# A change to a kernel

A Trainium2 kernel in raw Bass. Each change is traced through the code before it is run; then its result is given, and at the end why.

## The inputs

From the reference program:

~~~python
kernel_name = 'mk_gnn_preln_d4_gnn_r8_104db3'
~~~

The reference program's inputs, by name, type and shape:

~~~text
x: float32 [6250, 128]
src: int32 [106250]
dst: int32 [106250]
edge_weight: float32 [106250]
L0_gnn_Wq: float32 [128, 128]
L0_gnn_bq: float32 [128]
L0_gnn_Wk: float32 [128, 128]
L0_gnn_bk: float32 [128]
L0_gnn_Wv: float32 [128, 128]
L0_gnn_bv: float32 [128]
L0_gnn_Ws: float32 [128, 128]
L0_gnn_bs: float32 [128]
L0_gnn_Wg: float32 [384, 1]
L0_gnn_bg: float32 [1]
L0_gnn_gamma: float32 [128]
L0_gnn_beta: float32 [128]
L0_gnn_alpha: float32 []
L1_gnn_mlp_w1: float32 [256, 64]
L1_gnn_mlp_b1: float32 [64]
L1_gnn_mlp_w2: float32 [64, 1]
L1_gnn_mlp_b2: float32 [1]
L1_gnn_conv_w: float32 [128, 128]
L1_gnn_conv_b: float32 [128]
L2_gnn_W1: float32 [128, 128]
L2_gnn_b1: float32 [128]
L2_gnn_W2: float32 [128, 128]
L2_gnn_b2: float32 [128]
L3_gnn_W: float32 [4, 128, 32]
L3_gnn_a_l: float32 [4, 32, 1]
L3_gnn_a_r: float32 [4, 32, 1]
L3_gnn_bias: float32 [128]
~~~

## The kernel

This version passes the check below. Parts that the changes do not touch are left out, as marked.

~~~python
import concourse.bass as bass
from concourse import mybir
from contextlib import ExitStack
fp32 = mybir.dt.float32
bf16 = mybir.dt.bfloat16
i32 = mybir.dt.int32
ALU = mybir.AluOpType
ACT = mybir.ActivationFunctionType
AX = mybir.AxisListType.X
P = 128
N = 6250
E = 106250
F = 128
H = 4
D = F // H
NB = -(-N // P)
NTAIL = N - (NB - 1) * P
NPAD = NB * P
# ... lines 19 to 23 left out
ROWS = NPAD + P
GB = 7
GROUPS = NB // GB
# ... lines 27 to 30 left out
SCALE = 1.0 / float(D) ** 0.5
assert NB % GB == 0 and T % CH == 0 and BATCHES % 2 == 0
class Chain:
    def __init__(self, eng, sem, start=0):
        self.eng, self.sem, self.start, self.n = eng, sem, start, 0
    def link(self, ins):
        self.n += 1
        ins.then_inc(self.sem, 1)
        self.eng.wait_ge(self.sem, self.start + self.n)
class Phase(ExitStack):
    def __init__(self, nc):
        super().__init__()
        self.nc, self.sems = nc, []
    def __exit__(self, *exc):
        if self.sems and exc[0] is None:
            self.nc.clear_and_free_semaphores(self.sems)
            self.nc.all_engine_barrier()
        return super().__exit__(*exc)
def gnn_kernel(nc, a, out):
    ctx = ExitStack()
    def sb(name, shape, dt=fp32, where=None):
        return (where or ctx).enter_context(nc.sbuf_tensor(name, shape, dt))
    def ps(where, name, shape):
        return where.enter_context(nc.psum_tensor(name, shape, fp32))
    def sem(where, name):
        s = nc.alloc_semaphore(name)
        where.sems.append(s)
        return s
# ... lines 59 to 61 left out
    tab_ax = dram("tab_ax", [ROWS, F // 2 + F])
# ... lines 63 to 68 left out
    with ctx:
        x_nat = sb("x_nat", [P, NB, F])
        keep = sb("keep", [P, NB, F])
        acc = sb("acc", [P, ROWS])
# ... lines 73 to 77 left out
        ident = sb("ident", [P, P])
        dinv = sb("dinv", [P, 2 * NB])
        w_of = {k: sb("w_" + k, [P, n]) for k, n in (("gate", 2 * F), ("gcn", F), ("mid", F), ("gat", F + 2 * H))}
        b_gate = sb("b_gate", [P, 2 * F])
        wgs = sb("wgs", [P, F])
        wgc = sb("wgc", [P, 1])
# ... lines 84 to 86 left out
        row_of = {k: sb("r_" + k, [P, F]) for k in ("gamma", "beta", "gcn", "mid", "gat", "out", "mlp")}
        col = sb("col", [P, 3])
        near, near_stack = {}, {}
# ... lines 90 to 148 left out
                def _(ae):
                    for to, of in loads[:len(loads) // 2 - 1:-1]:
                        ae.dma_start(to, of).then_inc(s_ld, 16)
                    ae.wait_ge(s_zero, 1)
                    for k, name in enumerate(("L3_gnn_a_l", "L3_gnn_a_r")):
                        for h in range(H):
                            ae.dma_start(att[h * D:(h + 1) * D, k * H + h:k * H + h + 1], a[name][h]).then_inc(s_att, 16)
                    for t in tabs:
                        ae.dma_start(t[NPAD:ROWS, :], zero[:, 0:t.shape[1]]).then_inc(s_pad, 16)
# ... lines 158 to 186 left out
                def _(pool):
                    nc.gpsimd.iota(iota[:], [[1, P]], base=0, channel_multiplier=0,
                                   allow_small_or_imprecise_dtypes=True).then_inc(s_io, 1)
                    nc.gpsimd.iota(minus_p[:], [[0, 1]], base=0, channel_multiplier=-1,
                                   allow_small_or_imprecise_dtypes=True)
                    nc.gpsimd.iota(minus_q[:], [[0, 1]], base=-P, channel_multiplier=-1,
                                   allow_small_or_imprecise_dtypes=True)
                    nc.gpsimd.memset(ident[:], 0.0).then_inc(s_io, 1)
                    pool.wait_ge(s_io, 2)
                    nc.gpsimd.affine_select(out=ident[:], in_=ident[:], compare_op=ALU.not_equal, fill=1.0,
                                            base=0, pattern=[[-1, P]], channel_multiplier=1).then_inc(s_io, 1)
# ... lines 198 to 233 left out
                def _(pe):
                    pe.wait_ge(s_ld, 16 * len(loads))
                    pe.wait_ge(s_io, 3)
                    nc.tensor.transpose(pW[:, 0, :], w_of["gat"][:, 0:F], ident[:]).then_inc(s_gatT, 1)
                    pe.wait_ge(s_gatc, 1)
                    pe.wait_ge(s_att, 16 * 2 * H)
                    nc.tensor.matmul(pW[:, 1, 0:2 * H], gatT[:], att[:], start=True, stop=True).then_inc(s_wa, 1)
        def edge_pass():
            RW, WW, v0 = F // 2 + F, F // 2, F // 2
            RB, LB = 4, 3
# ... lines 244 to 305 left out
                    def _(pool):
                        for n in range(BATCHES):
                            b = n % RB
                            if n >= RB:
                                pool.wait_ge(s_pre, n - RB + 1)
                                pool.wait_ge(s_spill[b], 16 * (n // RB))
                            for u in range(TB):
                                t = n * TB + u
                                nc.gpsimd.indirect_dma_start(
                                    rows[:, b, u, :], None, tab_ax,
                                    bass.IndirectOffsetOnAxis(src_idx[:, t:t + 1], 0)).then_inc(s_rows[b], 16)
# ... lines 317 to 440 left out
        def attend(layer):
# ... lines 442 to 445 left out
            G = 4
# ... lines 447 to 449 left out
            R = {0: LAG + 2, 3: LAG + 9}[layer]
            LB = 3
            LOAD = 8
            FAR = 16
            with Phase(nc) as cx:
# ... lines 455 to 480 left out
                pA = ps(cx, L + "pA", [P, 2, G, P])
# ... lines 482 to 519 left out
                with nc.Block() as block:
# ... lines 521 to 541 left out
                    def _(pool):
                        for g in range(NG):
                            if g >= R:
                                pool.wait_ge(s_wrow, g - R + 1)
                            for u in range(G):
                                t = g * G + u
                                nc.gpsimd.indirect_dma_start(
                                    rows[:, g % R, u, :], None, table,
                                    bass.IndirectOffsetOnAxis(src_idx[:, t:t + 1], 0)).then_inc(s_rows[g % R], 16)
# ... lines 551 to 602 left out
                    def _(act_e):
# ... lines 604 to 614 left out
                        def one_hot(g):
                            if g >= 2:
                                act_e.wait_ge(s_sum, g - 1)
                            for u in range(G):
                                t = g * G + u
                                last = nc.scalar.activation(hotA[:, g % 2, u, :], iota[:], ACT.Square, scale=-1.0,
                                                            bias=local[:, t:t + 1])
# ... lines 622 to 640 left out
                    def _(dve):
# ... lines 642 to 730 left out
                        def add(g, u):
                            n = added(g - 1) if g else 1
                            at = ats[g * G % LOAD:g * G % LOAD + G]
# ... lines 734 to 753 left out
                        if layer == 3:
                            of = near["e"][:].rearrange("p (b h) -> p b h", h=H)
# ... lines 756 to 766 left out
                        for s in range(STEPS):
# ... lines 768 to 770 left out
                            if g >= 0 and g * G % LOAD == 0:
                                _, ats = nc.values_load_multi_w_load_instructions(
# ... lines 773 to 794 left out
        def weighted_sums(name):
            with Phase(nc) as cx:
                L = name + "_"
                RB, LB, SB = 3, 4, 3
# ... lines 799 to 810 left out
                pA = ps(cx, L + "pA", [P, SB, TB, P])
# ... lines 812 to 824 left out
                s_scaled = sem(cx, L + "s_scaled")
                with nc.Block() as block:
                    @block.sync
                    def _(sp):
                        def load_line(n):
                            if n >= LB:
                                sp.wait_ge(s_lo, n - LB + 1)
                            sp.dma_start(line[:, n % LB, :], bass.AP(tensor=src_lo.tensor, offset=n * (TB * P),
                                                                     ap=[[0, P], [1, TB * P]])).then_inc(s_line[n % LB], 16)
                        for n in range(LB - 1):
                            load_line(n)
                        for n in range(BATCHES):
                            if n >= RB:
                                sp.wait_ge(s_wrow, n - RB + 1)
                            sp.dma_start(rows[:, n % RB], spill[:, n * TB:(n + 1) * TB, :]).then_inc(s_rows[n % RB], 16)
                            if n + LB - 1 < BATCHES:
                                load_line(n + LB - 1)
                    @block.gpsimd
                    def _(pool):
# ... lines 844 to 858 left out
                    def _(pe):
# ... lines 860 to 887 left out
                    def _(act_e):
                        for n in range(BATCHES):
                            b = n % SB
                            if n >= SB:
                                act_e.wait_ge(s_sum, n - SB + 1)
                            for u in range(TB):
                                t = n * TB + u
                                last = nc.scalar.activation(hot[:, b, u, :], iota[:], ACT.Square, scale=-1.0,
                                                            bias=local[:, t:t + 1])
                            last.then_inc(s_square, 1)
                            act_e.wait_ge(s_square, n + 1)
                            nc.scalar.activation(hot[:, b], hot[:, b], ACT.Relu, scale=-1.0, bias=one[:]
                                                 ).then_inc(s_hot, 1)
                    @block.vector
                    def _(dve):
# ... lines 903 to 943 left out
                        for n in range(BATCHES + 3):
                            if n >= 3:
                                _, at = nc.values_load_multi_w_load_instructions(
# ... lines 947 to 957 left out
        def convolve(name):
            G, HOTS, R, LOAD = 4, 4, 8, 16
# ... lines 960 to 978 left out
            with Phase(nc) as cx:
# ... lines 980 to 983 left out
                turned = sb(L + "turned", [P, G * P], fp32, cx)
# ... lines 985 to 991 left out
                pA = ps(cx, L + "pA", [P, HOTS, G, P])
# ... lines 993 to 1011 left out
                with nc.Block() as block:
                    @block.sync
                    def _(sp):
                        def lines(k):
                            if k >= 1:
                                sp.wait_ge(s_code, k)
                            for to, of in ((lo, src_lo), (hi1, src_hi)):
                                sp.dma_start(to[:], bass.AP(tensor=of.tensor, offset=X0 + k * G * P,
                                                            ap=[[0, P], [1, G * P]])).then_inc(s_lines, 16)
                        lines(0)
                        for k in range(1, XG):
                            lines(k)
                    @block.gpsimd
                    def _(pool):
                        for g in range(NF):
                            if g >= R:
                                pool.wait_ge(s_sum, place["f", g - R] + 1)
                            for u in range(G):
                                t = g * G + u
                                nc.gpsimd.indirect_dma_start(
                                    rows[:, g % R, u, :], None, tab_row,
                                    bass.IndirectOffsetOnAxis(src_idx[:, t:t + 1], 0)).then_inc(s_rows[g % R], 16)
                    @block.scalar
                    def _(ae):
# ... lines 1036 to 1046 left out
                        for i in range(GROUPS):
                            of = keep[:, i * GB:(i + 1) * GB, :]
# ... lines 1049 to 1057 left out
                    def _(pe):
# ... lines 1059 to 1076 left out
                        for q, (kind, g) in enumerate(order):
# ... lines 1078 to 1085 left out
                            if kind == "f":
                                pe.wait_ge(s_rows[g % R], 16 * G * (g // R + 1))
                                of = rows[:, g % R]
                            else:
                                pe.wait_ge(s_x, g + 1)
                                of = rows_x[:, g % 2]
# ... lines 1092 to 1096 left out
                    def _(dve):
# ... lines 1098 to 1118 left out
                        def split(i):
                            of = keep[:, i * GB:(i + 1) * GB, :]
# ... lines 1121 to 1134 left out
                        done = 1
                        for q, (kind, g) in enumerate(order):
# ... lines 1137 to 1139 left out
                            if kind != "f":
                                _, at_x = nc.values_load_multi_w_load_instructions(
                                    base[0:1, t0:t0 + G], engines=[dve.engine], min_val=0, max_val=N,
                                    skip_runtime_bounds_check_because="base holds nodes")
                            elif t0 % LOAD == 0:
                                _, ats = nc.values_load_multi_w_load_instructions(
# ... lines 1146 to 1151 left out
                            for u in range(G):
                                at = ats[(t0 + u) % LOAD] if kind == "f" else at_x[u]
                                dve.wait_ge(s_add, done)
                                nc.vector.tensor_tensor(acc[:, bass.ds(at, P)], acc[:, bass.ds(at, P)],
                                                        pA[:, q % HOTS, u, :], ALU.add).then_inc(s_add, 1)
# ... lines 1157 to 1159 left out
        def node_phase(kind):
# ... lines 1161 to 1165 left out
            SW = {"in": 2 * F, "gate": F // 2 + F, "gat": F + H}.get(kind, 1)
# ... lines 1167 to 1170 left out
            RING = 4
            with Phase(nc) as cx:
                L = kind + "_"
                hb = sb(L + "hb", [P, 2, GB, F], fp32, cx)
                tmp = sb(L + "tmp", [P, GB, F], fp32, cx)
                hT = sb(L + "hT", [P, GB * P], fp32, cx)
                stats = sb(L + "stats", [P, GB, 6], fp32, cx)
                mv = sb(L + "mv", [P, GB, 2], fp32, cx)
                rss = sb(L + "rss", [P, 2, GB], fp32, cx)
                nbs = sb(L + "nbs", [P, 2, GB], fp32, cx)
                spacer = sb(L + "spacer", [P, 1], fp32, cx)
                slab = sb(L + "slab", [P, 2, GB, SW], fp32, cx)
                pA = ps(cx, L + "pA", [P, GB + 1, P])
                pH = ps(cx, L + "pH", [P, 8, P])
                pG = ps(cx, L + "pG", [P, RING, 4 * F])
                s_c = sem(cx, L + "s_c")
                s_sums = sem(cx, L + "s_sums")
                s_read = sem(cx, L + "s_read")
                s_var = sem(cx, L + "s_var")
                s_std = sem(cx, L + "s_std")
                s_nb = sem(cx, L + "s_nb")
                s_h = sem(cx, L + "s_h")
                s_ht = sem(cx, L + "s_ht")
                s_hT = sem(cx, L + "s_hT")
                s_mm = sem(cx, L + "s_mm")
                s_evd = sem(cx, L + "s_evd")
                s_eva = sem(cx, L + "s_eva")
                s_st = [sem(cx, L + f"s_st{b}") for b in range(2)]
                s_x = sem(cx, L + "s_x")
                if kind == "gate":
                    tm2 = sb(L + "tm2", [P, GB, F], fp32, cx)
                    gskip = sb(L + "gskip", [P, 2, GB, F], fp32, cx)
                    zskip = sb(L + "zskip", [P, GB], fp32, cx)
# ... lines 1204 to 1206 left out
                    s_skip = sem(cx, L + "s_skip")
                    s_z = sem(cx, L + "s_z")
                    s_gate = sem(cx, L + "s_gate")
                    s_var1 = sem(cx, L + "s_var1")
                    s_std1 = sem(cx, L + "s_std1")
                    s_nb1 = sem(cx, L + "s_nb1")
                    s_n1 = sem(cx, L + "s_n1")
                    s_scaled = sem(cx, L + "s_scaled")
                    s_affine = sem(cx, L + "s_affine")
                def of_group(v, g):
                    return v[:, g * GB:(g + 1) * GB, :]
                def rows_of(table, g, c0, c1):
                    return of_group(table[0:NPAD, c0:c1].rearrange("(b p) c -> p b c", p=P), g)
# ... lines 1220 to 1222 left out
                with nc.Block() as block:
                    @block.sync
                    def _(sp):
                        for g in range(GROUPS):
                            b = g % 2
                            if kind == "out":
# ... lines 1229 to 1231 left out
                                sp.dma_start(out[g * GB * P:end * P, :].rearrange("(b p) f -> p b f", p=P),
                                             x_nat[:, g * GB:end, :]).then_inc(s_st[b], 16)
                                if last:
                                    sp.dma_start(out[(NB - 1) * P:N, :], x_nat[0:NTAIL, NB - 1, :]
                                                 ).then_inc(s_st[1 - b], 16)
                                continue
                            if by_dve:
                                sp.wait_ge(s_evd, (g + 1) * GB)
                            if by_act:
                                sp.wait_ge(s_eva, (g + 1) * GB)
                            for table, c0, c1, at in stores:
                                of = slab[:, b, :, at:at + c1 - c0] if slabbed else of_group(keep, g)
                                sp.dma_start(rows_of(table, g, c0, c1), of).then_inc(s_st[b], 16)
                        m = max(len(stores), 1)
                        sp.wait_ge(s_st[0], 16 * m * ((GROUPS + 1) // 2))
                        sp.wait_ge(s_st[1], 16 * m * (GROUPS // 2) + (16 if kind == "out" else 0))
                    @block.gpsimd
                    def _(pool):
                        if kind == "gate":
                            def skip_part(g):
                                if g >= 2:
                                    pool.wait_ge(s_z, g - 1)
                                nc.gpsimd.tensor_tensor(gskip[:, g % 2], of_group(keep, g),
                                                        wgs[:].unsqueeze(1).to_broadcast([P, GB, F]), ALU.mult
                                                        ).then_inc(s_skip, 1)
                            def affine(g):
                                for u in range(GB):
                                    pool.wait_ge(s_n1, g * GB + u + 1)
                                    nc.gpsimd.tensor_tensor(tm2[:, u, :], tm2[:, u, :], row_of["gamma"][:], ALU.mult
                                                            ).then_inc(s_scaled, 1)
                                    if u >= 1:
                                        pool.wait_ge(s_scaled, g * GB + u)
                                        nc.gpsimd.tensor_tensor(tm2[:, u - 1, :], tm2[:, u - 1, :], row_of["beta"][:],
                                                                ALU.add)
                                pool.wait_ge(s_scaled, (g + 1) * GB)
                                nc.gpsimd.tensor_tensor(tm2[:, GB - 1, :], tm2[:, GB - 1, :], row_of["beta"][:], ALU.add
                                                        ).then_inc(s_affine, 1)
# ... lines 1269 to 1274 left out
                    def _(pe):
                        def turn_sums(g):
                            if g >= 1:
                                pe.wait_ge(s_read, g)
                            for u in range(GB):
                                at = (g * GB + u) * P
# ... lines 1281 to 1288 left out
                            last.then_inc(s_sums, 1)
                        if sums:
                            turn_sums(0)
                        for g in range(GROUPS):
# ... lines 1293 to 1296 left out
                            pe.wait_ge(s_h, g + 1)
                            if g >= 1:
                                pe.wait_ge(s_hT, g)
                            for u in range(GB):
                                last = nc.tensor.transpose(pH[:, u, :], hb[:, g % 2, u, :], ident[:])
                            last.then_inc(s_ht, 1)
                            pe.wait_ge(s_hT, g + 1)
                            for u in range(GB):
                                n = g * GB + u
                                if n >= RING and by_dve:
                                    pe.wait_ge(s_evd, n - RING + 1)
                                if n >= RING and by_act:
                                    pe.wait_ge(s_eva, n - RING + 1)
                                nc.tensor.matmul(pG[:, n % RING, 0:cols], hT[:, u * P:(u + 1) * P], w_of[kind][:],
                                                 start=True, stop=True).then_inc(s_mm, 1)
                    @block.scalar
                    def _(ae):
                        def normalise(g):
                            rs, nb = rss[:, g % 2], nbs[:, g % 2]
                            ae.wait_ge(s_var, g + 1)
                            nc.scalar.activation(rs, rs, ACT.Sqrt).then_inc(s_std, 1)
                            ae.wait_ge(s_nb, g + 1)
                            if g >= 2:
                                ae.wait_ge(s_ht, g - 1)
                            for u in range(GB):
                                last = nc.scalar.activation(hb[:, g % 2, u, :], x_nat[:, g * GB + u, :], ACT.Relu,
                                                            scale=rs[:, u:u + 1], bias=nb[:, u:u + 1])
                            last.then_inc(s_h, 1)
                        def gate(g):
                            ae.wait_ge(s_z, g + 1)
                            nc.scalar.activation(z[:, 1, :], z[:, 0, :], ACT.Sigmoid, bias=col[:, 1:2]).then_inc(s_gate, 1)
                            ae.wait_ge(s_var1, g + 1)
                            nc.scalar.activation(rs1[:], rs1[:], ACT.Sqrt).then_inc(s_std1, 1)
                            ae.wait_ge(s_nb1, g + 1)
                            for u in range(GB):
                                nc.scalar.activation(tm2[:, u, :], tmp[:, u, :], ACT.Identity, scale=rs1[:, u:u + 1],
                                                     bias=nb1[:, u:u + 1]).then_inc(s_n1, 1)
                        def turned(g):
                            ae.wait_ge(s_ht, g + 1)
                            if g >= 1:
                                ae.wait_ge(s_mm, g * GB)
                            nc.scalar.activation(hT[:, 0:4 * P].rearrange("p (u n) -> p u n", n=P), pH[:, 0:4, :], ACT.Copy)
                            nc.scalar.activation(hT[:, 4 * P:GB * P].rearrange("p (u n) -> p u n", n=P), pH[:, 4:GB, :],
                                                 ACT.Copy).then_inc(s_hT, 1)
                        def evict(g):
                            b = g % 2
                            if slabbed and kind != "gate" and g >= 2:
                                ae.wait_ge(s_st[b], 16 * len(stores) * (g // 2))
                            for u in range(GB):
                                n = g * GB + u
                                p = pG[:, n % RING, :]
                                ae.wait_ge(s_mm, n + 1)
                                if kind == "gate":
                                    ae.wait_ge(s_evd, n + 1)
# ... lines 1351 to 1354 left out
                                else:
                                    last = nc.scalar.activation(keep[:, n, :], p[:, 0:F], ACT.Copy,
                                                                scale=dinv[:, NB + n:NB + n + 1])
                                last.then_inc(s_eva, 1)
# ... lines 1359 to 1372 left out
                    def _(dve):
# ... lines 1374 to 1376 left out
                        def moments(of, rs, nb, var, std, done, g):
# ... lines 1378 to 1380 left out
                            nc.vector.memset(spacer[:], 0.0)
                            for u in range(GB):
                                last = nc.vector.bn_aggr(mv[:, u, :], stats[:, u, :])
                            c.link(last)
                            nc.vector.tensor_scalar(rs, mv[:, :, 1], 1e-5, None, ALU.add).then_inc(var, 1)
                            dve.wait_ge(std, g + 1)
                            c.link(nc.vector.reciprocal(rs, rs))
                            nc.vector.scalar_tensor_tensor(nb, mv[:, :, 0], -1.0, rs, ALU.mult, ALU.mult).then_inc(done, 1)
                        def own_moments(g):
                            moments(of_group(x_nat, g), rss[:, g % 2], nbs[:, g % 2], s_var, s_std, s_nb, g)
                        def mix(g):
                            agg, ki = pA[:, 0:GB, :], of_group(keep, g)
                            dve.wait_ge(s_skip, g + 1)
                            c.link(nc.vector.tensor_reduce(zskip[:], gskip[:, g % 2], AX, ALU.add))
                            dve.wait_ge(s_sums, g + 1)
                            nc.vector.tensor_tensor(z[:, 0, :], pA[:, GB, 0:GB], zskip[:], ALU.add).then_inc(s_z, 1)
                            c.link(nc.vector.tensor_tensor(tm2[:], ki, agg, ALU.subtract))
                            dve.wait_ge(s_gate, g + 1)
                            for u in range(GB):
                                last = nc.vector.scalar_tensor_tensor(tmp[:, u, :], tm2[:, u, :], z[:, 1, u:u + 1],
                                                                      pA[:, u, :], ALU.mult, ALU.add)
                            last.then_inc(s_read, 1)
                            dve.wait_ge(s_read, g + 1)
                            moments(tmp, rs1[:], nb1[:], s_var1, s_std1, s_nb1, g)
                        def join(g):
                            xi = of_group(x_nat, g)
                            dve.wait_ge(s_affine, g + 1)
                            c.link(nc.vector.tensor_scalar(tmp[:], tm2[:], 0.0, col[:, 2:3], ALU.min, ALU.mult))
                            c.link(nc.vector.scalar_tensor_tensor(tmp[:], tm2[:], 0.0, tmp[:], ALU.max, ALU.add))
                            c.link(nc.vector.tensor_tensor(xi, xi, tmp[:], ALU.add))
                            own_moments(g)
                        def combine(g):
                            xi = of_group(x_nat, g)
                            dve.wait_ge(s_sums, g + 1)
                            if kind == "out":
                                nc.vector.tensor_tensor(xi, pA[:, 0:GB, :], over_blocks(row_of["out"][:]), ALU.add
                                                        ).then_inc(s_x, 1)
                                dve.wait_ge(s_x, g + 1)
                                dve.sem_inc(s_read, 1)
                                return
                            to = hb[:, g % 2] if kind == "mid" else tmp[:]
                            if kind == "mid" and g >= 2:
                                dve.wait_ge(s_ht, g - 1)
                            for u in range(GB):
                                n = g * GB + u + (0 if kind == "gcn" else NB)
                                last = nc.vector.scalar_tensor_tensor(to[:, u, :], pA[:, u, :], dinv[:, n:n + 1],
                                                                      row_of[kind][:], ALU.mult, ALU.add)
                            last.then_inc(s_read, 1)
                            dve.wait_ge(s_read, g + 1)
                            if kind == "mid":
                                dve.sem_inc(s_h, 1)
                                return
                            if kind == "gat":
                                c.link(nc.vector.scalar_tensor_tensor(tmp[:], tmp[:], 0.1, tmp[:], ALU.mult, ALU.max))
                            c.link(nc.vector.tensor_tensor(xi, xi, tmp[:], ALU.add))
                            own_moments(g)
                        def evict(g):
                            b = g % 2
                            if g >= 2:
                                dve.wait_ge(s_st[b], 16 * len(stores) * (g // 2))
                            for u in range(GB):
                                n = g * GB + u
                                p = pG[:, n % RING, :]
                                dve.wait_ge(s_mm, n + 1)
                                if kind == "in":
                                    nc.vector.tensor_tensor(slab[:, b, u, :], p[:, 0:2 * F], b_in[:, 0:2 * F], ALU.add)
                                    nc.vector.tensor_tensor(close[:, n * NW:(n + 1) * NW], p[:, 2 * F:3 * F],
                                                            b_in[:, 2 * F:3 * F], ALU.add)
                                    last = nc.vector.tensor_tensor(keep[:, n, :], p[:, 3 * F:4 * F], b_in[:, 3 * F:4 * F],
                                                                   ALU.add)
                                else:
                                    nc.vector.tensor_tensor(slab[:, b, u, :], p[:, 0:SW], b_gate[:, 0:SW], ALU.add)
                                    last = nc.vector.tensor_tensor(close[:, n * NW:(n + 1) * NW], p[:, SW:SW + NW],
                                                                   b_gate[:, SW:SW + NW], ALU.add)
                                last.then_inc(s_evd, 1)
                        if NW:
                            nc.vector.memset(close[:, NB * NW:(NB + 1) * NW], 0.0)
                        if kind == "gate":
                            mix(0)
                            join(0)
                            for g in range(GROUPS):
                                if g + 1 < GROUPS:
                                    mix(g + 1)
                                evict(g)
                                if g + 1 < GROUPS:
                                    join(g + 1)
                        elif kind == "in":
                            own_moments(0)
                            for g in range(GROUPS):
                                if g + 1 < GROUPS:
                                    own_moments(g + 1)
                                evict(g)
# ... lines 1473 to 1478 stand in the diff
        near_stack["k"].close()
        middle = ctx.enter_context(ExitStack())
# ... lines 1481 to 1487 stand in the diff
        middle.close()
        node_phase("gcn")
        convolve("sum2")
        node_phase("mid")
        convolve("sum3")
        near["e"] = sb("near_e", [P, (NB + 1) * H])
        node_phase("gat")
        attend(3)
        node_phase("out")
_WEIGHTS = ['L0_gnn_Wq', 'L0_gnn_bq', 'L0_gnn_Wk', 'L0_gnn_bk', 'L0_gnn_Wv', 'L0_gnn_bv', 'L0_gnn_Ws', 'L0_gnn_bs',
            'L0_gnn_Wg', 'L0_gnn_bg', 'L0_gnn_gamma', 'L0_gnn_beta', 'L0_gnn_alpha', 'L1_gnn_mlp_w1', 'L1_gnn_mlp_b1',
            'L1_gnn_mlp_w2', 'L1_gnn_mlp_b2', 'L1_gnn_conv_w', 'L1_gnn_conv_b', 'L2_gnn_W1', 'L2_gnn_b1', 'L2_gnn_W2',
            'L2_gnn_b2', 'L3_gnn_W', 'L3_gnn_a_l', 'L3_gnn_a_r', 'L3_gnn_bias']
def kernel(**inputs):
    import numpy as _np
    import concourse.bacc as _bacc
    from concourse import mybir as _mybir
    from concourse.bass_utils import run_bass_kernel_spmd as _run
    def by_tile(v, fill):
        line = _np.full(EP, fill, v.dtype)
        line[:E] = v
        return _np.ascontiguousarray(line.reshape(T, P).T)
    src, dst = _np.asarray(inputs["src"]), _np.asarray(inputs["dst"])
    line = _np.full((1, EP + 2), N, dst.dtype)
    line[0, 0] = line[0, -1] = -1
    line[0, 1:1 + E] = dst
    src_pt = by_tile(src, 0)
    arrays = {"x": _np.ascontiguousarray(inputs["x"]), "src_pt": src_pt, "dst_pt": by_tile(dst, N),
              "src_run": _np.ascontiguousarray(src_pt.T).reshape(P, T),
              "dst_line": line, "ew_pt": by_tile(_np.asarray(inputs["edge_weight"]), 0)}
    for name in _WEIGHTS:
        w = _np.ascontiguousarray(inputs[name])
        arrays[name] = w.reshape(1) if w.ndim == 0 else w
    nc = _bacc.Bacc("TRN2", target_bir_lowering=False, num_devices=1)
    args = {n: nc.dram_tensor("in_" + n, v.shape, _mybir.dt.from_np(v.dtype), kind="ExternalInput").ap()
            for n, v in arrays.items()}
# ... lines 1524 to 1527 left out
~~~

## The check

Each version is built for the chip and then run in the instruction-level simulator with its race detector on. The run must end, and the outputs must be finite and agree with the reference within bounds. A version can fail by a data race, a semaphore race, a deadlock, NaN or inf, wrong values, a read of memory that it has not written, or a refusal by the build. The simulator fills memory that was never written with NaN and refuses most reads of bytes that still belong to an earlier tile.

## Change 1, to the kernel above

~~~diff
--- before.py
+++ after.py
@@ -1473,6 +1473,236 @@
                         else:
                             for g in range(GROUPS):
                                 combine(g)
+        def gate_phase():
+            HF = F // 2
+            RING = 4
+            with Phase(nc) as cx:
+                L = "gate_"
+                hb = sb(L + "hb", [P, 2, GB, F], fp32, cx)
+                tmp = sb(L + "tmp", [P, 2, GB, F], fp32, cx)
+                tm2 = sb(L + "tm2", [P, 2, GB, F], fp32, cx)
+                gskip = sb(L + "gskip", [P, 2, GB, F], fp32, cx)
+                hT = sb(L + "hT", [P, GB * P], fp32, cx)
+                slab = sb(L + "slab", [P, 2, GB, HF], fp32, cx)
+                stats = sb(L + "stats", [P, 2, GB, 6], fp32, cx)
+                mv = sb(L + "mv", [P, 2, GB, 2], fp32, cx)
+                rs = sb(L + "rs", [P, 2, 2, GB], fp32, cx)
+                nb = sb(L + "nb", [P, 2, 2, GB], fp32, cx)
+                z = sb(L + "z", [P, 2, GB], fp32, cx)
+                zgate = sb(L + "zgate", [P, 2, GB], fp32, cx)
+                zskip = sb(L + "zskip", [P, GB], fp32, cx)
+                spacer = sb(L + "spacer", [P, 1], fp32, cx)
+                pA = ps(cx, L + "pA", [P, GB + 1, P])
+                pH = ps(cx, L + "pH", [P, 8, P])
+                pG = ps(cx, L + "pG", [P, RING, 4 * F])
+                s_c = sem(cx, L + "s_c")
+                s_skip = sem(cx, L + "s_skip")
+                s_sums = sem(cx, L + "s_sums")
+                s_z = sem(cx, L + "s_z")
+                s_gate = sem(cx, L + "s_gate")
+                s_read = sem(cx, L + "s_read")
+                s_var1 = sem(cx, L + "s_var1")
+                s_std1 = sem(cx, L + "s_std1")
+                s_nb1 = sem(cx, L + "s_nb1")
+                s_n1 = sem(cx, L + "s_n1")
+                s_scaled = sem(cx, L + "s_scaled")
+                s_affine = sem(cx, L + "s_affine")
+                s_var = sem(cx, L + "s_var")
+                s_std = sem(cx, L + "s_std")
+                s_nb = sem(cx, L + "s_nb")
+                s_h = sem(cx, L + "s_h")
+                s_ht = sem(cx, L + "s_ht")
+                s_hT = sem(cx, L + "s_hT")
+                s_mm = sem(cx, L + "s_mm")
+                s_evd = sem(cx, L + "s_evd")
+                s_eva = sem(cx, L + "s_eva")
+                s_st = [sem(cx, L + f"s_st{b}") for b in range(2)]
+                FIRST = 4
+                def of_group(v, g):
+                    return v[:, g * GB:(g + 1) * GB, :]
+                def rows_of(table, g, c0, c1):
+                    return of_group(table[0:NPAD, c0:c1].rearrange("(b p) c -> p b c", p=P), g)
+                with nc.Block() as block:
+                    @block.sync
+                    def _(sp):
+                        for g in range(GROUPS):
+                            sp.wait_ge(s_eva, (g + 1) * GB)
+                            sp.dma_start(rows_of(tab_ax, g, 0, HF), slab[:, g % 2]).then_inc(s_st[g % 2], 16)
+                            sp.dma_start(rows_of(tab_ax, g, HF, HF + F), of_group(keep, g)).then_inc(s_st[g % 2], 16)
+                        sp.wait_ge(s_st[0], 32 * ((GROUPS + 1) // 2))
+                        sp.wait_ge(s_st[1], 32 * (GROUPS // 2))
+                    @block.gpsimd
+                    def _(pool):
+                        def skip_part(g):
+                            if g >= 2:
+                                pool.wait_ge(s_z, g - 1)
+                            nc.gpsimd.tensor_tensor(gskip[:, g % 2], of_group(keep, g),
+                                                    wgs[:].unsqueeze(1).to_broadcast([P, GB, F]), ALU.mult
+                                                    ).then_inc(s_skip, 1)
+                        def affine(g):
+                            t = tm2[:, g % 2]
+                            for u in range(GB):
+                                pool.wait_ge(s_n1, g * GB + u + 1)
+                                nc.gpsimd.tensor_tensor(t[:, u, :], t[:, u, :], row_of["gamma"][:], ALU.mult
+                                                        ).then_inc(s_scaled, 1)
+                                if u >= 1:
+                                    pool.wait_ge(s_scaled, g * GB + u)
+                                    nc.gpsimd.tensor_tensor(t[:, u - 1, :], t[:, u - 1, :], row_of["beta"][:], ALU.add)
+                            pool.wait_ge(s_scaled, (g + 1) * GB)
+                            nc.gpsimd.tensor_tensor(t[:, GB - 1, :], t[:, GB - 1, :], row_of["beta"][:], ALU.add
+                                                    ).then_inc(s_affine, 1)
+                        skip_part(0)
+                        for g in range(GROUPS):
+                            if g + 1 < GROUPS:
+                                skip_part(g + 1)
+                            affine(g)
+                    @block.tensor
+                    def _(pe):
+                        def turn_sums(g):
+                            if g >= 1:
+                                pe.wait_ge(s_read, g)
+                            for u in range(GB):
+                                at = (g * GB + u) * P
+                                nc.tensor.matmul(pA[:, u, :], acc[:, at:at + P], ident[:], start=True, stop=True)
+                                last = nc.tensor.matmul(pA[:, GB, u:u + 1], acc[:, at:at + P], wgc[:, 0:1],
+                                                        start=True, stop=True)
+                            last.then_inc(s_sums, 1)
+                        def project(g):
+                            if g >= 1:
+                                pe.wait_ge(s_hT, 2 * g)
+                            for u in range(GB):
+                                pe.wait_ge(s_h, g * GB + u + 1)
+                                nc.tensor.transpose(pH[:, u, :], hb[:, g % 2, u, :], ident[:]).then_inc(s_ht, 1)
+                            for u in range(GB):
+                                n = g * GB + u
+                                if u == 0:
+                                    pe.wait_ge(s_hT, 2 * g + 1)
+                                if u == FIRST:
+                                    pe.wait_ge(s_hT, 2 * g + 2)
+                                if n >= RING:
+                                    pe.wait_ge(s_eva, n - RING + 1)
+                                nc.tensor.matmul(pG[:, n % RING, 0:2 * F], hT[:, u * P:(u + 1) * P], w_of["gate"][:],
+                                                 start=True, stop=True).then_inc(s_mm, 1)
+                        turn_sums(0)
+                        for i in range(GROUPS + 1):
+                            if i + 1 < GROUPS:
+                                turn_sums(i + 1)
+                            if i >= 1:
+                                project(i - 1)
+                    @block.scalar
+                    def _(ae):
+                        def gate(g):
+                            ae.wait_ge(s_z, g + 1)
+                            nc.scalar.activation(zgate[:, g % 2, :], z[:, g % 2, :], ACT.Sigmoid, bias=col[:, 1:2]
+                                                 ).then_inc(s_gate, 1)
+                        def deviation(g, k, var, std):
+                            ae.wait_ge(var, g + 1)
+                            nc.scalar.activation(rs[:, k, g % 2], rs[:, k, g % 2], ACT.Sqrt).then_inc(std, 1)
+                        def mixed_norm(g):
+                            ae.wait_ge(s_nb1, g + 1)
+                            for u in range(GB):
+                                nc.scalar.activation(tm2[:, g % 2, u, :], tmp[:, g % 2, u, :], ACT.Identity,
+                                                     scale=rs[:, 0, g % 2, u:u + 1], bias=nb[:, 0, g % 2, u:u + 1]
+                                                     ).then_inc(s_n1, 1)
+                        def normalise(g):
+                            ae.wait_ge(s_nb, g + 1)
+                            if g >= 2:
+                                ae.wait_ge(s_ht, (g - 1) * GB)
+                            for u in range(GB):
+                                nc.scalar.activation(hb[:, g % 2, u, :], x_nat[:, g * GB + u, :], ACT.Relu,
+                                                     scale=rs[:, 1, g % 2, u:u + 1], bias=nb[:, 1, g % 2, u:u + 1]
+                                                     ).then_inc(s_h, 1)
+                        def turned(g):
+                            ae.wait_ge(s_ht, g * GB + FIRST)
+                            if g >= 1:
+                                ae.wait_ge(s_mm, g * GB)
+                            nc.scalar.activation(hT[:, 0:FIRST * P].rearrange("p (u n) -> p u n", n=P), pH[:, 0:FIRST, :],
+                                                 ACT.Copy).then_inc(s_hT, 1)
+                            ae.wait_ge(s_ht, (g + 1) * GB)
+                            nc.scalar.activation(hT[:, FIRST * P:GB * P].rearrange("p (u n) -> p u n", n=P),
+                                                 pH[:, FIRST:GB, :], ACT.Copy).then_inc(s_hT, 1)
+                        def evict(g):
+                            if g >= 2:
+                                ae.wait_ge(s_st[g % 2], 32 * (g // 2))
+                            for u in range(GB):
+                                n = g * GB + u
+                                p = pG[:, n % RING, :]
+                                ae.wait_ge(s_evd, n + 1)
+                                nc.scalar.activation(keep[:, n, :], p[:, HF:HF + F], ACT.Copy)
+                                nc.scalar.activation(slab[:, g % 2, u, :], p[:, 0:HF], ACT.Copy).then_inc(s_eva, 1)
+                        for i in range(GROUPS + 2):
+                            if i < GROUPS:
+                                gate(i)
+                            if i >= 2:
+                                evict(i - 2)
+                            if 1 <= i <= GROUPS:
+                                deviation(i - 1, 1, s_var, s_std)
+                            if i < GROUPS:
+                                deviation(i, 0, s_var1, s_std1)
+                                mixed_norm(i)
+                            if 1 <= i <= GROUPS:
+                                normalise(i - 1)
+                                turned(i - 1)
+                    @block.vector
+                    def _(dve):
+                        c = Chain(dve, s_c)
+                        def variance(of, k, g, var):
+                            for u in range(GB):
+                                last = nc.vector.bn_stats(stats[:, k, u, :], of[:, u, :])
+                            c.link(last)
+                            nc.vector.memset(spacer[:], 0.0)
+                            for u in range(GB):
+                                last = nc.vector.bn_aggr(mv[:, k, u, :], stats[:, k, u, :])
+                            c.link(last)
+                            nc.vector.tensor_scalar(rs[:, k, g % 2], mv[:, k, :, 1], 1e-5, None, ALU.add).then_inc(var, 1)
+                        def scale_shift(k, g, std, done):
+                            dve.wait_ge(std, g + 1)
+                            c.link(nc.vector.reciprocal(rs[:, k, g % 2], rs[:, k, g % 2]))
+                            nc.vector.scalar_tensor_tensor(nb[:, k, g % 2], mv[:, k, :, 0], -1.0, rs[:, k, g % 2],
+                                                           ALU.mult, ALU.mult).then_inc(done, 1)
+                        def gate_input(g):
+                            dve.wait_ge(s_skip, g + 1)
+                            c.link(nc.vector.tensor_reduce(zskip[:], gskip[:, g % 2], AX, ALU.add))
+                            dve.wait_ge(s_sums, g + 1)
+                            nc.vector.tensor_tensor(z[:, g % 2, :], pA[:, GB, 0:GB], zskip[:], ALU.add).then_inc(s_z, 1)
+                            c.link(nc.vector.tensor_tensor(tm2[:, g % 2], of_group(keep, g), pA[:, 0:GB, :], ALU.subtract))
+                        def mix(g):
+                            dve.wait_ge(s_gate, g + 1)
+                            for u in range(GB):
+                                last = nc.vector.scalar_tensor_tensor(tmp[:, g % 2, u, :], tm2[:, g % 2, u, :],
+                                                                      zgate[:, g % 2, u:u + 1], pA[:, u, :],
+                                                                      ALU.mult, ALU.add)
+                            last.then_inc(s_read, 1)
+                            dve.wait_ge(s_read, g + 1)
+                            variance(tmp[:, g % 2], 0, g, s_var1)
+                        def join(g):
+                            xi, t, v = of_group(x_nat, g), tmp[:, g % 2], tm2[:, g % 2]
+                            dve.wait_ge(s_affine, g + 1)
+                            c.link(nc.vector.tensor_scalar(t, v, 0.0, col[:, 2:3], ALU.min, ALU.mult))
+                            c.link(nc.vector.scalar_tensor_tensor(t, v, 0.0, t, ALU.max, ALU.add))
+                            c.link(nc.vector.tensor_tensor(xi, xi, t, ALU.add))
+                            variance(xi, 1, g, s_var)
+                        def evict(g):
+                            for u in range(GB):
+                                n = g * GB + u
+                                dve.wait_ge(s_mm, n + 1)
+                                nc.vector.tensor_tensor(near["b"][:, n * HF:(n + 1) * HF],
+                                                        pG[:, n % RING, HF + F:2 * F], b_gate[:, HF + F:2 * F], ALU.add
+                                                        ).then_inc(s_evd, 1)
+                        nc.vector.memset(near["b"][:, NB * HF:(NB + 1) * HF], 0.0)
+                        for i in range(GROUPS + 2):
+                            if i < GROUPS:
+                                gate_input(i)
+                            if i >= 2:
+                                evict(i - 2)
+                            if 1 <= i <= GROUPS:
+                                join(i - 1)
+                            if i < GROUPS:
+                                mix(i)
+                            if 1 <= i <= GROUPS:
+                                scale_shift(1, i - 1, s_std, s_nb)
+                            if i < GROUPS:
+                                scale_shift(0, i, s_std1, s_nb1)
         node_phase("in")
         first.close()
         attend(0)
@@ -1481,7 +1711,7 @@
         score = sb("score", [P, T], fp32, middle)
         near_stack["b"] = ctx.enter_context(ExitStack())
         near["b"] = sb("near_b", [P, (NB + 1) * (F // 2)], fp32, near_stack["b"])
-        node_phase("gate")
+        gate_phase()
         edge_pass()
         near_stack["b"].close()
         weighted_sums("sum1")
~~~

### Trace

1. The hunks, in order. Hunk 1 adds `gate_phase()`: its own SBUF set (`hb`, `tmp`, `tm2`, `gskip` two groups deep, `hT`, `slab` of HF=64 columns, `stats`, `mv`, `rs`, `nb`, `z`, `zgate`), PSUM `pA`, `pH`, `pG`, 23 semaphores and five engine programs; it writes `x_nat`, `keep`, `near["b"]` and `tab_ax`. Hunk 2 replaces `node_phase("gate")` by `gate_phase()`. NB = 49, GB = 7, GROUPS = 7.

2. Space. Big SBUF buffers, new: hb, tmp, tm2, gskip 7168 each, hT 3584, slab 3584 = 35840 bytes per partition. Old: hb 7168, tmp 3584, hT 3584, slab (192 columns) 10752, tm2 3584, gskip 7168 = 35840. Equal. The small ones go from about 480 to 816 bytes. The whole total cannot be formed, but growth is about 336 bytes. PSUM: pA 8·512 B = 2 banks, pH 2, pG 4: exactly the 8 banks.

3. Does the DVE/ACT/Pool/PE order close a cycle? First trip i=0: DVE `gate_input(0)` needs s_skip 1 (`skip_part(0)`) and s_sums 1 (`turn_sums(0)`), raises s_z to 1. ACT `gate(0)` raises s_gate to 1; DVE `mix(0)` raises s_read and s_var1 to 1; ACT `deviation(0,0)` raises s_std1; DVE `scale_shift(0,0)` raises s_nb1; ACT `mixed_norm(0)` takes s_n1 to 7. Pool goes skip 0, skip 1, affine 0, so s_affine becomes 1.

4. Trip i=1: DVE `gate_input(1)` needs s_sums 2; PE `turn_sums(1)` waits s_read 1, met. `join(0)` needs s_affine 1, met, and raises s_var. `mix(1)` needs s_gate 2, from ACT's `gate(1)` at the head of its trip. ACT then does `deviation(0,1)`, `deviation(1,0)`, and waits s_nb1 2; DVE gives s_nb through `scale_shift(1,0)` before s_nb1, both fed by the Sqrts in that order. ACT `normalise(0)` raises s_h to 7; PE, past `turn_sums(2)` (s_read 2), does `project(0)`.

5. Trip i=2, where eviction begins: DVE `gate_input(2)` needs s_skip 3; Pool's `skip_part(2)` needs s_z 1 and follows affine 0, met. It raises s_z to 3 before `evict(0)`, so ACT's `gate(2)` passes to its own `evict(0)`. PE matmul n=4 waits s_eva 1; ACT raises that after s_evd 1, which DVE raises after s_mm 1. The ring moves. DVE then `join(1)`: Pool affine 1 needs s_n1 14, given by ACT in trip 1. `turn_sums(3)` follows `project(0)` on PE and needs s_read 3 from `mix(2)`, which follows `gate_input(2)`, `evict(0)` and `join(1)`. No cycle.

6. Last trips: at i=7 PE runs only `project(6)`, DVE `evict(5)`, `join(6)`, `scale_shift(1,6)`; ACT `evict(5)`, `deviation(6,1)`, `normalise(6)`, `turned(6)`. At i=8 both evict group 6. SP's final counts: s_st[0] gets 4 groups × 32 = 128 and waits `32 * ((GROUPS + 1) // 2)` = 128; s_st[1] gets and waits 96. Everything ends.

7. Is a pH bank read while PE writes it? Slots 0–3 fill 2048 bytes, one bank; slots 4–6 lie in the next. ACT reads `pH[:, 0:FIRST, :]` after s_ht g·7+4, while PE may write slots 4–6 in the other bank. The Trainium skill's PSUM page makes same bank and quadrant the hazard; different banks are clean. The next group's transposes wait s_hT 2g, after both copies. Closed by `pe.wait_ge(s_hT, 2 * g)`.

8. hT: the first copy of group g waits s_mm g·7, so all matmuls of g−1 have finished. Matmuls u=0..3 wait s_hT 2g+1, u=4..6 wait 2g+2; while the first four run, ACT writes only columns from 4P on. Disjoint bytes.

9. pG: one bank per slot. DVE reads columns 192:256, then ACT reads 64:192 and 0:64 after s_evd n+1, so the two never read one bank together. PE reuses slot n%4 at n+4 after s_eva n+1, attached to ACT's last read. pA: DVE reads after s_sums; PE rewrites after s_read g, attached to the last `mix` read. ScalarE never touches pA.

10. Double buffers. `tm2[g%2]` is rewritten by `gate_input(g)`; its previous reader `join(g-2)` ran on DVE in trip g−1, with Pool and ACT behind s_affine. `tmp[g%2]` is rewritten by `mix(g)`, after that same join. `hb`: `normalise(g)` waits s_ht (g−1)·7, all transposes of g−2. `rs`/`nb` with k=0: their ACT readers precede s_affine. With k=1, g+2 comes in trip g+3, after `evict(g)` waited every s_mm of group g, hence every s_h. `z` and `zgate`: s_gate and s_z order them. `gskip`: s_z g−1 follows the linked reduce.

11. Same-engine read after write on DVE, which the skill says needs a semaphore: reduce, subtract, the three elementwise instructions of `join`, bn_stats, bn_aggr and reciprocal pass through `c.link`; mix waits s_read before `variance`; sqrt returns through std. `mv[:, k]` survives until its `scale_shift`, because the other variance uses the other k.

12. `keep`: ACT overwrites group g in trip g+2. Pool's read is behind s_skip and DVE's subtraction is linked before later s_evd. The DMA reads it after s_eva (g+1)·7. `slab` reuse at g=2 waits 32, at g=4 64, i.e. both stores of the earlier group; nobody else raises that semaphore before then.

13. Operands: each VectorE instruction has at most one PSUM input, Pool has none, starts are at partition 0. `near["b"]` slices n·64 match its (NB+1)·64 width, and its tail is memset.

14. Values: does dropping the bias matter? Old `evict` added `b_gate[:, 0:SW]` to slab's 192 columns; the new one copies columns 0:192 plainly and adds only `b_gate[:, HF + F:2 * F]`. The filling of `b_gate` and the old ACT gate eviction into `keep` are left out. The names suggest one HF-wide mlp bias needed on one side, with the conv bias added later by `row_of["gcn"]`; zeros in columns 0:192 fit that. Printed lines do not settle it, nor show a fault.

15. Weighing. Synchronisation closes everywhere traced, and space is level. The riskiest new access is ACT reading half of pH while PE transposes into the other half, closed by the FIRST=4 bank boundary and `ae.wait_ge(s_ht, g * GB + FIRST)`. The remaining doubt is wrong values from the unseen `b_gate` columns or an unseen scale on `keep`. The forecast is a pass.

Verdict before the run: it passes the check (chance of passing: 82 in 100).

### Result

The version passed the check. It also gave the right result on a Trainium2 chip.

## Why change 1 passed

A near version failed with a data race:

~~~text
PsumBankConflict: PSUM bank conflict (core 0): Activation READ(gate_pG) and the earlier DVE READ(gate_pG) both use PSUM bank 4, partitions 0-31, and nothing orders them: the earlier instruction is DVE instruction #2855 and engine Activation is only synchronized with DVE instructions through #2853.
Prior Instruction I-33700 : DVE TensorTensor wait:S[gate_s_mm]>=1 out=[dt.float32@near_b_set:[[3200, 128], [1, 64]]] in=[dt.float32@gate_pG_set+192:[[2048, 128], [1, 64]], dt.float32@b_gate_set+192:[[256, 128], [1, 64]]] op=AluOpType.add  update:S[gate_s_evd]++1
[cut]
~~~

From that version to this one:

~~~diff
--- before.py
+++ after.py
@@ -1581,5 +1581,4 @@
                                     pe.wait_ge(s_hT, 2 * g + 2)
                                 if n >= RING:
-                                    pe.wait_ge(s_evd, n - RING + 1)
                                     pe.wait_ge(s_eva, n - RING + 1)
                                 nc.tensor.matmul(pG[:, n % RING, 0:2 * F], hT[:, u * P:(u + 1) * P], w_of["gate"][:],
@@ -1629,5 +1628,5 @@
                                 n = g * GB + u
                                 p = pG[:, n % RING, :]
-                                ae.wait_ge(s_mm, n + 1)
+                                ae.wait_ge(s_evd, n + 1)
                                 nc.scalar.activation(keep[:, n, :], p[:, HF:HF + F], ACT.Copy)
                                 nc.scalar.activation(slab[:, g % 2, u, :], p[:, 0:HF], ACT.Copy).then_inc(s_eva, 1)
~~~

The riskiest place is a `pG` bank, which two engines read: DVE takes columns 192 to 255 into `near["b"]`, ACT takes 64 to 191 into `keep` and 0 to 63 into `slab`. The columns are disjoint, but the PSUM page says two engines may not access one bank and quadrant at once, reads included.

`ae.wait_ge(s_evd, n + 1)` puts ACT's reads after DVE's, whose completion raises `s_evd`. The next use of the slot is ordered by `pe.wait_ge(s_eva, n - RING + 1)`: `s_eva` follows ACT's last read, which itself followed DVE's, so one wait covers both readers.

The near version had `ae.wait_ge(s_mm, n + 1)` there. Both readers then started from the same matmul, and the message names the pair: Activation READ and DVE READ of `gate_pG`, bank 4, nothing ordering them. The DVE instruction waits `S[gate_s_mm]>=1` and reads `gate_pG_set+192`, so it is the read for n = 0. The near version's extra PE wait on `s_evd` guarded only the reuse of the slot, not the two readers of one filling. The deciding rule comes from the skill page and the message together.

The trace in hindsight. The forecast was right, and step 9 decided it: it named DVE's columns, slot reuse through `s_eva` and ACT's wait on `s_evd` n+1, the last of which differs from the near version.

Step 15 ranked the `pH` halves as the riskiest access; they are closed as step 7 says, but the near version's run failed at `pG`.

Step 14 rested on left-out lines, the filling of `b_gate` and the old ACT eviction. The passing values settle its doubt about the dropped bias, and step 15's about a scale on `keep`. Step 2 could not form the total; the accepted build settles space. The chip run gave the right result too.

To carry over. When a change lets two engines drain one PSUM bank and quadrant, check that one reader waits on the other's completion rather than on the matmul alone, even where their columns are disjoint. Then check that the wait before the bank's reuse follows the last of the two.
